# A change to a kernel

A Trainium2 kernel in raw Bass. Each change is traced through the code before it is run; then its result is given, and at the end why.

## The inputs

From the reference program:

~~~python
kernel_name = 'mk_macaron_d1_jaxref_r8_b4f904'
~~~

The reference program's inputs, by name, type and shape:

~~~text
L0_attn_u: float32 [8, 512, 128]
L0_attn_WA: float32 [128, 128]
L0_attn_WB: float32 [128, 128]
L0_attn_WAf: float32 [128, 128]
L0_attn_WBf: float32 [128, 128]
L0_attn_w1: float32 [1, 128]
L0_attn_w2: float32 [1, 128]
L0_attn_b: float32 [1]
L0_attn_Wc: float32 [1, 128]
L0_ffn_centroids: float32 [64, 128]
L0_ffn_expert_biases: float32 [64]
L0_ffn_Ws_up: float32 [128, 64]
L0_ffn_Ws_down: float32 [64, 128]
L0_ffn_W_up: float32 [64, 128, 64]
L0_ffn_W_down: float32 [64, 64, 128]
~~~

## The kernel

This version passes the check below.

~~~python
from contextlib import ExitStack
import concourse.bass as bass
from concourse import mybir
B, T, D = 8, 512, 128
E, F, TOPK = 64, 64, 8
P = 128
NB = T // P
R = P // E
NJ = F // R
NT = NJ + 1
RING = 5
SLOTS = -(-NT // RING) * RING
LAG = RING + 1
GRING = LAG + 1
ORING = 4
NLOW = (NT // 2 + 1, NT // 2)
AW = D + 2
AS = 256
NPIECE = 4
JP = NJ // NPIECE
NSPLIT = 8
JS = NJ // NSPLIT
VW = 3
LN_EPS = 1e-5
SUM_EPS = 1e-8
WARM_START, WARM_ROWS, WARM_ROUTE = 12, 3, 3
TAKEN = -3.0e38
class Phase:
    def __init__(self, p, q, at, prep=None, norm0=None, mid=None, norm2=None, keep=None, post=None, first=False, use=None):
        self.p, self.q, self.at, self.first, self.late = p, q, at, first, at.get("late")
        self.use = p // 2 if isinstance(p, int) else use
        self.steady_a, self.steady_b = prep is not None and post is not None, prep is not None and mid is not None and norm2 is None
        self.prep, self.norm0, self.mid, self.norm2, self.keep, self.post = prep, norm0, mid, norm2, keep, post
NORM0 = ("stat0", "aggr0", "rstd0", "norm0")
AT_FIRST = {
    "x_t": 15, "x_copy": 15, "x_split": 29, "aff": 18, "sig": 21, "bias": 19, "max": 21, "take": 21,
    "gate": 21, "sum": 21, "inv": 28, "cw_t": 33, "cw_copy": 33,
    "stat0": (7, 8), "aggr0": 8, "rstd0": 9, "norm0": (11, 12),
    "v": 11, "v_copy": 14, "wu_hi": (None, None, 2, 5, 8, 12, 16, 20),
    "wu_lo": (None, None, 5, 7, 11, 15, 19, 23), "wd_hi": (None, 3, 6, 10, 14, 18, 22, 24),
    "wd_lo": (None, 5, 9, 13, 17, 21, 25, 27),
    "late": 3,
}
AT_SECOND = {
    "x_t": 27, "x_copy": 27, "x_split": 28, "aff": 29, "sig": 30, "bias": 29, "max": 30, "take": 30,
    "gate": 30, "sum": 30, "inv": 34,
    "y_t": 5, "x1": 6, "stat1": (7, 7), "aggr1": 8, "rstd1": 8, "norm1": (9, 10), "xu": 11, "u_t": 14,
    "u_copy": 14, "attn": 17, "tanh": 18, "gamma": 16, "t1": 18, "x2": (19, 19),
    "stat2": (20, 21), "aggr2": 21, "rstd2": 22, "norm2": (23, 23),
    "y": 2,
    "stat0": (11, 12), "aggr0": 13, "rstd0": 13, "norm0": (15, 16),
    "keep": 26,
}
AT_THIRD = {
    "x_t": 4, "x_copy": 4, "x_split": 5, "aff": 7, "sig": 9, "bias": 8, "max": 9, "take": 9,
    "gate": 9, "sum": 9, "inv": 15, "cw_t": 19, "cw_copy": 19,
    "y_t": 6, "x1": 8, "stat1": (10, 12), "aggr1": 13, "rstd1": 14, "norm1": (16, 18), "xu": 19, "u_t": 22,
    "u_copy": 22, "attn": 25, "tanh": 25, "gamma": 25, "t1": 25, "x2": (27, 28),
    "stat2": (29, 30), "aggr2": 30, "rstd2": 31, "norm2": (33, 34),
    "late": 3,
}
AT_STEADY_A = {
    "x_t": 6, "x_copy": 6, "x_split": 9, "aff": 10, "sig": 13, "bias": 11, "max": 13, "take": 13,
    "gate": 13, "sum": 13, "inv": 21, "cw_t": 26, "cw_copy": 26,
    "y_t": 6,
    "stat0": (20, 22), "aggr0": 24, "rstd0": 25, "norm0": (28, 30),
    "y": 2, "out": 8, "keep": 11,
}
AT_STEADY_B = {
    "x_t": 1, "x_copy": 1, "x_split": 3, "aff": 6, "sig": 8, "bias": 7, "max": 8, "take": 8,
    "gate": 8, "sum": 8, "inv": 15, "cw_t": 19, "cw_copy": 19,
    "y_t": 6, "x1": 8, "stat1": (10, 12), "aggr1": 13, "rstd1": 14, "norm1": (16, 18), "xu": 19, "u_t": 22,
    "u_copy": 22, "attn": 25, "tanh": 25, "gamma": 25, "t1": 25, "x2": (27, 28),
    "stat2": (29, 30), "aggr2": 30, "rstd2": 31, "norm2": (33, 34),
    "y": 2,
}
AT_MID_PREP = {
    "x_t": 27, "x_copy": 27, "x_split": 28, "aff": 29, "sig": 30, "bias": 29, "max": 30, "take": 30,
    "gate": 30, "sum": 30, "inv": 34,
    "y_t": 5, "x1": 6, "stat1": (7, 7), "aggr1": 8, "rstd1": 8, "norm1": (9, 10), "xu": 11, "u_t": 14,
    "u_copy": 14, "attn": 17, "tanh": 18, "gamma": 16, "t1": 18, "x2": (19, 19),
    "stat2": (20, 21), "aggr2": 21, "rstd2": 22, "norm2": (23, 23),
    "y": 2,
}
AT_LAST = {
    "y_t": 4,
    "out": 4, "keep": 11, "late": 2,
}
def over_phases(eng, phase):
    phase(Phase(0, 0, AT_FIRST, prep=(0, 0, 1), norm0=1, first=True))
    phase(Phase(1, 1, AT_SECOND, mid=0, norm2=0, prep=(1, 2, 0), keep=0, norm0=2))
    phase(Phase(2, 0, AT_THIRD, prep=(1, 0, 2), mid=1))
    with eng.Fori(2, B - 1) as c:
        phase(Phase(2 * c - 1, 1, AT_STEADY_A, norm2=c - 1, post=c - 2, prep=(c, 2, c - 1), keep=c - 1, norm0=c + 1, use=c - 1))
        phase(Phase(2 * c, 0, AT_STEADY_B, prep=(c, 0, c + 1), mid=c, use=c))
    c = B - 1
    at = {k: v for k, v in AT_STEADY_A.items() if k not in NORM0}
    phase(Phase(2 * c - 1, 1, at, norm2=c - 1, post=c - 2, prep=(c, 2, c - 1), keep=c - 1))
    phase(Phase(2 * c, 0, AT_MID_PREP, mid=c, norm2=c, prep=(c, 2, c)))
    phase(Phase(2 * c + 1, 1, AT_LAST, post=c - 1, keep=c))
def build(nc, x, ident_in, cent_t, ebias, ws_up, ws_down, w_up, w_down, wb, wb_t, wbf, wbf_t, w1, w2, b_in, out):
    fp32, fp32r = mybir.dt.float32, mybir.dt.float32r
    ALU, ACT, AX = mybir.AluOpType, mybir.ActivationFunctionType, mybir.AxisListType
    ctx = ExitStack()
    with ctx:
        def sb(name, shape, dt=fp32):
            return ctx.enter_context(nc.sbuf_tensor(name, shape, dt))
        def sem(name):
            return ctx.enter_context(nc.semaphore(name))
        wu_raw, wd_raw = sb("wu_raw", [P, NJ, P]), sb("wd_raw", [P, NJ, P])
        wu_hi, wu_lo = sb("wu_hi", [P, NJ, P], fp32r), sb("wu_lo", [P, NJ, P], fp32r)
        wd_hi, wd_lo = sb("wd_hi", [P, NJ, P], fp32r), sb("wd_lo", [P, NJ, P], fp32r)
        SU, SD = 0, P
        A1, A2 = SD + D, SD + D + AW
        I1, I2 = A2 + AW, A2 + 2 * AW
        SW = I2 + AW
        sm_raw = sb("sm_raw", [P, SW])
        sm_hi, sm_lo = sb("sm_hi", [P, A1], fp32r), sb("sm_lo", [P, A1], fp32r)
        ce_raw = sb("ce_raw", [P, E])
        wb_sb, wbf_sb = sb("wb_sb", [P, P]), sb("wbf_sb", [P, P])
        ident = sb("ident", [P, P])
        bias_b = sb("bias_b", [P, E])
        b_col, b_half = sb("b_col", [P, 1]), sb("b_half", [P, 1])
        neg_half = sb("neg_half", [P, NB])
        x_raw = sb("x_raw", [P, T])
        x_hi = [sb(f"x_hi{q}", [P, T], fp32r) for q in range(2)]
        x_lo = [sb(f"x_lo{q}", [P, T], fp32r) for q in range(2)]
        cw = [sb(f"cw{q}", [P, T]) for q in range(2)]
        gated = sb("gated", [P, ORING, T])
        g_hi, g_lo = sb("g_hi", [P, GRING, T], fp32r), sb("g_lo", [P, GRING, T], fp32r)
        x_in, x_res = sb("x_in", [P, NB, D]), sb("x_res", [P, NB, D])
        x1, x2, x2_kept = sb("x1", [P, NB, D]), sb("x2", [P, NB, D]), sb("x2_kept", [P, NB, D])
        out_sb = sb("out_sb", [P, NB, D])
        normed = [sb(f"normed{k}", [P, NB, D]) for k in range(3)]
        xu = sb("xu", [P, NB, D])
        y_sb = sb("y_sb", [P, T])
        stats = [sb(f"stats{k}", [P, NB, 6]) for k in range(3)]
        mv = [sb(f"mv{k}", [P, NB, 2]) for k in range(3)]
        var_eps = [sb(f"var_eps{k}", [P, NB]) for k in range(3)]
        rstd = [sb(f"rstd{k}", [P, NB]) for k in range(3)]
        th, gamma = sb("th", [P, NB]), sb("gamma", [P, NB])
        u_mid = sb("u_mid", [P, T + 2])
        e0, e1 = sb("e0", [P, P]), sb("e1", [P, P])
        zeros_r = sb("zeros_r", [P, P], fp32r)
        sig, biased, taken = sb("sig", [P, NB, E]), sb("biased", [P, NB, E]), sb("taken", [P, NB, E])
        top = sb("top", [P, NB, TOPK])
        w_sel, w_dup = sb("w_sel", [P, NB, E + 1]), sb("w_dup", [P, NB, E, R])
        w_sum, w_inv = sb("w_sum", [P, NB]), sb("w_inv", [P, NB])
        up = [ctx.enter_context(nc.psum_tensor(f"up{i}", [P, T], fp32)) for i in range(RING)]
        y_ps = ctx.enter_context(nc.psum_tensor("y_ps", [P, T], fp32))
        side = ctx.enter_context(nc.psum_tensor("side", [P, 2 * T], fp32))
        side0, side1 = side[:, 0:T], side[:, T:2 * T]
        att = side[:, :].rearrange("p (n c) -> p n c", c=AS)
        aff = side1.rearrange("p (n d) -> p n d", n=NB)[:, :, 0:E]
        side_rows = [s.rearrange("p (n d) -> p n d", n=NB) for s in (side0, side1)]
        small_in = [sem(f"small_in{i}") for i in range(4)]
        wu_in, wd_in = [sem(f"wu_in{i}") for i in range(NPIECE)], [sem(f"wd_in{i}") for i in range(NPIECE)]
        consts_set, v_done, sm_hi_done, sm_lo_done = (sem(s) for s in ("consts_set", "v_done", "sm_hi_done", "sm_lo_done"))
        half_normed, half_turned = sem("half_normed"), sem("half_turned")
        v_copied, half_b_done = sem("v_copied"), sem("half_b_done")
        wu_hi_done, wd_hi_done = sem("wu_hi_done"), sem("wd_hi_done")
        wd_lo_done = [sem("wd_lo_done_vector"), sem("wd_lo_done_pool")]
        wu_lo_done = sem("wu_lo_done")
        up_done, silu_done, gate_done, hi_done = (sem(s) for s in ("up_done", "silu_done", "gate_done", "hi_done"))
        lo_done = [sem("lo_done_vector"), sem("lo_done_pool")]
        down_done, y_copied, y_turned = sem("down_done"), sem("y_copied"), sem("y_turned")
        x_in_done, x_res_done, out_stored = sem("x_in_done"), sem("x_res_done"), sem("out_stored")
        stat_done, mv_done = [sem(f"stat_done{k}") for k in range(3)], [sem(f"mv_done{k}") for k in range(3)]
        eps_done, rstd_done = [sem(f"eps_done{k}") for k in range(3)], [sem(f"rstd_done{k}") for k in range(3)]
        norm_done = [sem(f"norm_done{k}") for k in range(3)]
        def pair(name):
            return [sem(f"{name}{q}") for q in range(2)]
        x_turned, x_copied, x_hi_done, x_lo_done = pair("x_turned"), pair("x_copied"), pair("x_hi_done"), pair("x_lo_done")
        aff_done = pair("aff_done")
        sig_done, bias_done, top_done, taken_done = pair("sig_done"), pair("bias_done"), pair("top_done"), pair("taken_done")
        sel_done, sum_done, inv_done = pair("sel_done"), pair("sum_done"), pair("inv_done")
        first_dup_done = sem("first_dup_done")
        dup_done, cw_turned, cw_done = pair("dup_done"), pair("cw_turned"), pair("cw_done")
        x1_done, xu_done, u_turned, u_copied = (sem(s) for s in ("x1_done", "xu_done", "u_turned", "u_copied"))
        att_done, tanh_done, gamma_done, t1_done = (sem(s) for s in ("att_done", "tanh_done", "gamma_done", "t1_done"))
        x2_done, kept_done, out_done = sem("x2_done"), sem("kept_done"), sem("out_done")
        held, power_set = sem("held"), sem("power_set")
        norm_from = [x_in, x1, x2]
        norm_from_done = [None, x1_done, x2_done]
        def before(t):
            return (0, t) if t >= 0 else (1, t + SLOTS)
        def low_count(ph, t):
            back, t = before(t)
            return NLOW[t % 2] * (ph.p - back) + t // 2 + 1
        def halves(ph, name, t):
            at = ph.at.get(name, ())
            blocks = [n for h, a in enumerate(at) if a == t for n in range(h * NB // 2, (h + 1) * NB // 2)]
            return blocks, bool(blocks) and blocks[-1] == NB - 1
        def half(h, n):
            return slice(h * n // 2, (h + 1) * n // 2)
        def hold(eng, s, value):
            eng.wait_ge(s, value)
            if not isinstance(value, int):
                eng.sem_inc(held, 1)
        def rows(ap, n):
            return ap[:, n * P:(n + 1) * P]
        spread_operands = (w_dup[:, :, :, :], w_sel[:, :, 0:E].unsqueeze(3).to_broadcast([P, NB, E, R]),
                           w_inv[:, :].unsqueeze(2).unsqueeze(3).to_broadcast([P, NB, E, R]))
        block = ctx.enter_context(nc.Block())
        @block.sync
        def _(sp):
            def rows_of(dram, c):
                return dram[bass.ds(c, 1), :, :].rearrange("o (n p) d -> p (o n) d", p=P)
            def load_x(c, wait=True):
                if wait:
                    sp.wait_ge(norm_done[0], c)
                sp.dma_start(x_in[:, :, :], rows_of(x, c)).then_inc(x_in_done, 16)
            def load_res(c, wait=True):
                if wait:
                    sp.wait_ge(x1_done, c)
                sp.dma_start(x_res[:, :, :], rows_of(x, c)).then_inc(x_res_done, 16)
            def store(c):
                sp.wait_ge(out_done, c + 1)
                sp.dma_start(rows_of(out, c), out_sb[:, :, :]).then_inc(out_stored, 16)
            def load_pieces(i):
                js = slice(i * JP, (i + 1) * JP)
                sp.dma_start(wu_raw[:, js, :], w_up[:, js, :]).then_inc(wu_in[i], 16)
                sp.dma_start(wd_raw[:, js, :], w_down[:, js, :]).then_inc(wd_in[i], 16)
            load_x(0, wait=False)
            sp.dma_start(ce_raw[:, :], cent_t).then_inc(small_in[0], 16)
            sp.dma_start(ident[:, :], ident_in).then_inc(small_in[0], 16)
            sp.dma_start(bias_b[:, :], ebias.partition_broadcast(P)).then_inc(small_in[0], 16)
            for h in range(2):
                sp.dma_start(sm_raw[:, SU + h * F:SU + (h + 1) * F], ws_up).then_inc(small_in[1], 16)
                sp.dma_start(sm_raw[h * F:(h + 1) * F, SD:SD + D], ws_down).then_inc(small_in[1], 16)
            load_pieces(0)
            load_pieces(1)
            load_x(1)
            sp.dma_start(wb_sb[:, :], wb).then_inc(small_in[2], 16)
            sp.dma_start(wbf_sb[:, :], wbf).then_inc(small_in[2], 16)
            sp.dma_start(b_col[:, :], b_in.partition_broadcast(P)).then_inc(small_in[2], 16)
            sp.wait_ge(consts_set, 1)
            sp.dma_start(sm_raw[:, I1 + D:I1 + D + 1], w1).then_inc(small_in[2], 16)
            sp.dma_start(sm_raw[:, I2 + D:I2 + D + 1], w2).then_inc(small_in[2], 16)
            load_pieces(2)
            sp.dma_start(sm_raw[:, A1:A1 + D], wb_t).then_inc(small_in[3], 16)
            sp.dma_start(sm_raw[:, A2:A2 + D], wbf_t).then_inc(small_in[3], 16)
            sp.dma_start(sm_raw[:, I1:I1 + D], ident_in).then_inc(small_in[3], 16)
            sp.dma_start(sm_raw[:, I2:I2 + D], ident_in).then_inc(small_in[3], 16)
            load_pieces(3)
            load_res(0, wait=False)
            load_x(2)
            load_res(1)
            with sp.Fori(2, B - 1) as c:
                load_x(c + 1)
                store(c - 2)
                sp.wait_ge(out_stored, 16 * (c - 1))
                load_res(c)
            store(B - 3)
            sp.wait_ge(out_stored, 16 * (B - 2))
            load_res(B - 1)
            store(B - 2)
            for h in range(2):
                sp.wait_ge(out_done, B + h)
                sp.dma_start(rows_of(out, B - 1)[:, half(h, NB), :], out_sb[:, half(h, NB), :]).then_inc(out_stored, 16)
            sp.wait_ge(out_stored, 16 * (B + 1))
        @block.gpsimd
        def _(pool):
            def rstd_of(k, c):
                hold(pool, mv_done[k], c + 1)
                nc.gpsimd.tensor_scalar_add(var_eps[k][:, :], mv[k][:, :, 1], LN_EPS).then_inc(eps_done[k], 1)
                pool.wait_ge(eps_done[k], c + 1)
                nc.gpsimd.tensor_tensor(rstd[k][:, :], var_eps[k][:, :], neg_half[:, :], ALU.pow).then_inc(rstd_done[k], 1)
            def x_split(q, n):
                hold(pool, x_copied[q], n + 1)
                nc.gpsimd.tensor_copy(x_hi[q][:, :], x_raw[:, :]).then_inc(x_hi_done[q], 1)
                pool.wait_ge(x_hi_done[q], n + 1)
                nc.gpsimd.tensor_tensor(x_lo[q][:, :], x_raw[:, :], x_hi[q][:, :].bitcast(fp32),
                                        ALU.subtract).then_inc(x_lo_done[q], 1)
            def low_part(ph, t):
                i = t % GRING
                pool.wait_ge(hi_done, NT * ph.p + t + 1)
                nc.gpsimd.tensor_tensor(g_lo[:, i, :], gated[:, t // 2 % ORING, :], g_hi[:, i, :].bitcast(fp32),
                                        ALU.subtract).then_inc(lo_done[1], 1)
            def split_up(i):
                js = slice(i * JS, (i + 1) * JS)
                pool.wait_ge(wu_hi_done, i + 1)
                nc.gpsimd.tensor_tensor(wu_lo[:, js, :], wu_raw[:, js, :], wu_hi[:, js, :].bitcast(fp32),
                                        ALU.subtract).then_inc(wu_lo_done, 1)
            def split_down(i):
                js = slice(i * JS, (i + 1) * JS)
                pool.wait_ge(wd_hi_done, i + 1)
                nc.gpsimd.tensor_tensor(wd_lo[:, js, :], wd_raw[:, js, :], wd_hi[:, js, :].bitcast(fp32),
                                        ALU.subtract).then_inc(wd_lo_done[1], 1)
            def phase(ph):
                for t in range(SLOTS):
                    if (t - 1) % 2 and 0 < t <= NT:
                        low_part(ph, t - 1)
                    if t in ph.at.get("wu_lo", ()):
                        split_up(ph.at["wu_lo"].index(t))
                    if t in ph.at.get("wd_lo", ())[VW:]:
                        split_down(ph.at["wd_lo"].index(t))
                    for k, c in ((0, ph.norm0), (1, ph.mid), (2, ph.mid)):
                        if ph.at.get(f"rstd{k}") == t:
                            rstd_of(k, c)
                    if ph.at.get("xu") == t:
                        pool.wait_ge(norm_done[1], ph.mid + 1)
                        nc.gpsimd.tensor_tensor(xu[:, :, :], x1[:, :, :], normed[1][:, :, :], ALU.add).then_inc(xu_done, 1)
                    if ph.at.get("gamma") == t:
                        hold(pool, tanh_done, ph.mid + 1)
                        nc.gpsimd.tensor_scalar(gamma[:, :], th[:, :], 0.5, 0.5, ALU.mult, ALU.add).then_inc(gamma_done, 1)
                    if ph.at.get("keep") == t:
                        if ph.post is not None:
                            pool.wait_ge(out_done, ph.post + 1)
                        hold(pool, x2_done, ph.keep + 1)
                        nc.gpsimd.tensor_copy(x2_kept[:, :, :], x2[:, :, :]).then_inc(kept_done, 1)
                    if ph.at.get("x_split") == t:
                        x_split(1 - ph.q, ph.prep[0])
            nc.gpsimd.memset(neg_half[:, :], -0.5).then_inc(power_set, 1)
            pool.wait_ge(power_set, 1)
            rstd_of(0, 0)
            pool.wait_ge(sm_hi_done, 1)
            nc.gpsimd.tensor_tensor(sm_lo[:, :], sm_raw[:, 0:A1], sm_hi[:, :].bitcast(fp32), ALU.subtract).then_inc(sm_lo_done, 1)
            split_up(0)
            split_up(1)
            over_phases(pool, phase)
        @block.scalar
        def _(act):
            def x_copy(q, n):
                act.wait_ge(x_turned[q], n + 1)
                nc.scalar.copy(x_raw[:, :], side1).then_inc(x_copied[q], 1)
            def sigmoid(q, n):
                act.wait_ge(bias_done[q], n + 1)
                nc.scalar.activation(sig[:, :, :], aff, ACT.Sigmoid).then_inc(sig_done[q], 1)
            def cw_copy(q, n):
                act.wait_ge(cw_turned[q], n + 1)
                nc.scalar.copy(cw[q][:, :], side0).then_inc(cw_done[q], 1)
            def silu(ph, t):
                i = t % RING
                act.wait_ge(up_done, NT * ph.p + t + 1)
                nc.scalar.activation(up[i][:, :], up[i][:, :], ACT.Silu).then_inc(silu_done, 1)
            def high_part(ph, t):
                if t > 0:
                    act.wait_ge(gate_done, NJ * ph.p + t)
                else:
                    act.wait_ge(silu_done, NT * ph.p + t + 1)
                src = gated[:, t // 2 % ORING, :] if t % 2 else up[t % RING][:, :]
                nc.scalar.copy(g_hi[:, t % GRING, :], src).then_inc(hi_done, 1)
            def y_copy(p):
                act.wait_ge(down_done, NT * p)
                act.wait_ge(y_turned, p - 1)
                nc.scalar.copy(y_sb[:, :], y_ps[:, :]).then_inc(y_copied, 1)
            def u_copy(c):
                act.wait_ge(u_turned, c + 1)
                nc.scalar.copy(u_mid[:, 1:T], side1[:, 1:T])
                nc.scalar.copy(e0[:, 0:1], side1[:, 0:1])
                nc.scalar.copy(e1[:, P - 1:P], side1[:, T - 1:T]).then_inc(u_copied, 1)
            def phase(ph):
                if ph.late is not None:
                    for t in range(ph.late + 1):
                        silu(ph, t)
                        if t == 1:
                            high_part(ph, 0)
                    cw_copy(ph.q, ph.use)
                    if not ph.first:
                        y_copy(ph.p)
                for t in range(SLOTS):
                    if t < NT and (ph.late is None or t > ph.late):
                        silu(ph, t)
                    if t <= NT and t > (ph.late is not None):
                        high_part(ph, t - 1)
                    if t in ph.at.get("wu_hi", ()):
                        split_up(ph.at["wu_hi"].index(t))
                    if t in ph.at.get("wd_hi", ()):
                        split_down(ph.at["wd_hi"].index(t))
                    if ph.at.get("y") == t:
                        y_copy(ph.p)
                    if ph.at.get("x_copy") == t:
                        x_copy(1 - ph.q, ph.prep[0])
                    if ph.at.get("sig") == t:
                        sigmoid(1 - ph.q, ph.prep[0])
                    if ph.at.get("cw_copy") == t:
                        cw_copy(1 - ph.q, ph.prep[0])
                    if ph.at.get("u_copy") == t:
                        u_copy(ph.mid)
                    if ph.at.get("tanh") == t:
                        act.wait_ge(att_done, ph.mid + 1)
                        nc.scalar.activation(th[:, :].unsqueeze(2), att[:, :, D:D + 1], ACT.Tanh, bias=b_half[:, :],
                                             scale=0.5).then_inc(tanh_done, 1)
            def split_up(i):
                js = slice(i * JS, (i + 1) * JS)
                act.wait_ge(wu_in[i * NPIECE // NSPLIT], 16)
                nc.scalar.copy(wu_hi[:, js, :], wu_raw[:, js, :]).then_inc(wu_hi_done, 1)
            def split_down(i):
                js = slice(i * JS, (i + 1) * JS)
                act.wait_ge(wd_in[i * NPIECE // NSPLIT], 16)
                nc.scalar.copy(wd_hi[:, js, :], wd_raw[:, js, :]).then_inc(wd_hi_done, 1)
            act.wait_ge(power_set, 1)
            nc.scalar.activation(th[:, :], neg_half[:, :], ACT.Sigmoid)
            act.wait_ge(small_in[1], 64)
            nc.scalar.copy(sm_hi[:, :], sm_raw[:, 0:A1]).then_inc(sm_hi_done, 1)
            act.wait_ge(half_turned, 1)
            nc.scalar.copy(x_raw[:, half(0, T)], side0[:, half(0, T)])
            act.wait_ge(x_turned[0], 1)
            nc.scalar.copy(x_raw[:, half(1, T)], side1[:, half(1, T)]).then_inc(x_copied[0], 1)
            split_up(0)
            split_up(1)
            split_down(0)
            sigmoid(0, 0)
            over_phases(act, phase)
            for h in range(2):
                act.wait_ge(down_done, 2 * B * NT)
                act.wait_ge(y_turned, 2 * B - 1)
                nc.scalar.copy(y_sb[:, half(h, T)], y_ps[:, half(h, T)]).then_inc(y_copied, 1)
        @block.vector
        def _(dve):
            def stat(k, c, blocks=range(NB), last=True):
                if k == 0:
                    dve.wait_ge(x_in_done, 16 * (c + 1))
                else:
                    dve.wait_ge(norm_from_done[k], c + 1)
                for n in blocks:
                    made = nc.vector.bn_stats(stats[k][:, n, :], norm_from[k][:, n, :])
                if last:
                    made.then_inc(stat_done[k], 1)
            def aggr(k, c):
                hold(dve, stat_done[k], c + 1)
                for n in range(NB):
                    last = nc.vector.bn_aggr(mv[k][:, n, :], stats[k][:, n, :])
                last.then_inc(mv_done[k], 1)
            def norm(k, c, blocks=range(NB), last=True, part=None):
                dve.wait_ge(rstd_done[k], c + 1)
                for n in blocks:
                    made = nc.vector.tensor_scalar(normed[k][:, n, :], norm_from[k][:, n, :], mv[k][:, n, 0:1],
                                                   rstd[k][:, n:n + 1], ALU.subtract, ALU.mult)
                if last:
                    made.then_inc(norm_done[k], 1)
                elif part is not None:
                    made.then_inc(part, 1)
            def add_bias(q, n):
                dve.wait_ge(aff_done[q], n + 1)
                nc.vector.tensor_tensor(biased[:, :, :], aff, bias_b[:, :].unsqueeze(1).to_broadcast([P, NB, E]),
                                        ALU.add).then_inc(bias_done[q], 1)
            def find_top(q, n):
                hold(dve, bias_done[q], n + 1)
                for m in range(NB):
                    last = nc.vector.max(top[:, m, :], biased[:, m, :])
                last.then_inc(top_done[q], 1)
            def take_top(q, n):
                hold(dve, top_done[q], n + 1)
                for m in range(NB):
                    last = nc.vector.match_replace(taken[:, m, :], top[:, m, :], biased[:, m, :], TAKEN)
                last.then_inc(taken_done[q], 1)
            def select(q, n):
                dve.wait_ge(sig_done[q], n + 1)
                dve.wait_ge(taken_done[q], n + 1)
                nc.vector.scalar_tensor_tensor(w_sel[:, :, 0:E], taken[:, :, :], TAKEN, sig[:, :, :],
                                               ALU.is_equal, ALU.mult).then_inc(sel_done[q], 1)
            def sum_up(q, n):
                dve.wait_ge(sel_done[q], n + 1)
                nc.vector.reduce_sum(w_sum[:, :], w_sel[:, :, :], axis=AX.X).then_inc(sum_done[q], 1)
            def invert(q, n):
                dve.wait_ge(sum_done[q], n + 1)
                nc.vector.reciprocal(w_inv[:, :], w_sum[:, :]).then_inc(inv_done[q], 1)
            def spread(q, n):
                dve.wait_ge(inv_done[q], n + 1)
                nc.vector.tensor_tensor(*spread_operands, ALU.mult).then_inc(dup_done[q], 1)
            def gate(ph, t):
                i = t % RING
                dve.wait_ge(silu_done, NT * ph.p + t + 1)
                nc.vector.tensor_tensor(gated[:, t // 2 % ORING, :] if t % 2 else up[i][:, :], up[i][:, :], cw[ph.q][:, :],
                                        ALU.mult).then_inc(gate_done, 1)
            def low_part(ph, t):
                i = t % GRING
                ps, lo = (slice(0, P), g_lo) if t > 0 else (slice(F, P), g_hi)
                dve.wait_ge(hi_done, NT * ph.p + t + 1)
                nc.vector.tensor_tensor(lo[ps, i, :], up[t % RING][ps, :], g_hi[ps, i, :].bitcast(fp32),
                                        ALU.subtract).then_inc(lo_done[0], 1)
            def split_low(lo, raw, hi, i, made, done):
                js = slice(i * JS, (i + 1) * JS)
                dve.wait_ge(made, i + 1)
                nc.vector.tensor_tensor(lo[:, js, :], raw[:, js, :], hi[:, js, :].bitcast(fp32),
                                        ALU.subtract).then_inc(done, 1)
            def last_sum(p, c):
                dve.wait_ge(y_turned, p)
                dve.wait_ge(kept_done, c + 1)
                nc.vector.scalar_tensor_tensor(out_sb[:, :, :], side_rows[0], 0.5, x2_kept[:, :, :],
                                               ALU.mult, ALU.add).then_inc(out_done, 1)
            def phase(ph):
                q = 1 - ph.q
                n = ph.prep[0] if ph.prep else None
                for t in range(SLOTS):
                    if t == 1:
                        low_part(ph, 0)
                        dve.wait_ge(cw_done[ph.q], ph.use + 1)
                    if 0 < t < NT:
                        gate(ph, t)
                    if t % 2 and 1 < t <= NT:
                        low_part(ph, t - 1)
                    if t in ph.at.get("wd_lo", ())[:VW]:
                        split_low(wd_lo, wd_raw, wd_hi, ph.at["wd_lo"].index(t), wd_hi_done, wd_lo_done[0])
                    if ph.at.get("v_copy") == t:
                        dve.wait_ge(small_in[2], 80)
                        nc.vector.tensor_scalar_mul(b_half[:, :], b_col[:, :], 0.5).then_inc(half_b_done, 1)
                        dve.wait_ge(v_done, 1)
                        nc.vector.tensor_copy(sm_raw[:, A1 + D:A1 + AW], side0[:, 256:258]).then_inc(v_copied, 1)
                        nc.vector.tensor_copy(sm_raw[:, A2 + D:A2 + AW], side0[:, 258:260]).then_inc(v_copied, 1)
                    for k, c in ((0, ph.norm0), (1, ph.mid), (2, ph.mid)):
                        blocks, last = halves(ph, f"stat{k}", t)
                        if blocks:
                            stat(k, c, blocks, last)
                        if ph.at.get(f"aggr{k}") == t:
                            aggr(k, c)
                        blocks, last = halves(ph, f"norm{k}", t)
                        if blocks:
                            norm(k, c, blocks, last)
                    for name, step in (("bias", add_bias), ("max", find_top), ("take", take_top), ("gate", select), ("sum", sum_up), ("inv", invert),
                                       ("inv", spread)):
                        if ph.at.get(name) == t:
                            step(q, n)
                    if ph.at.get("x1") == t:
                        dve.wait_ge(y_turned, ph.p)
                        dve.wait_ge(x_res_done, 16 * (ph.mid + 1))
                        nc.vector.scalar_tensor_tensor(x1[:, :, :], side_rows[0], 0.5, x_res[:, :, :],
                                                       ALU.mult, ALU.add).then_inc(x1_done, 1)
                    if ph.at.get("t1") == t:
                        dve.wait_ge(tanh_done, ph.mid + 1)
                        nc.vector.tensor_tensor(att[:, :, 0:D], att[:, :, 0:D], normed[1][:, :, :],
                                                ALU.subtract).then_inc(t1_done, 1)
                    blocks, last = halves(ph, "x2", t)
                    if blocks:
                        dve.wait_ge(t1_done, ph.mid + 1)
                        dve.wait_ge(gamma_done, ph.mid + 1)
                        dve.wait_ge(xu_done, ph.mid + 1)
                        dve.wait_ge(kept_done, ph.mid)
                        for m in blocks:
                            made = nc.vector.scalar_tensor_tensor(x2[:, m, :], att[:, m, 0:D], gamma[:, m:m + 1], xu[:, m, :],
                                                                  ALU.mult, ALU.add)
                        if last:
                            made.then_inc(x2_done, 1)
                    if ph.at.get("out") == t:
                        last_sum(ph.p, ph.post)
            nc.vector.memset(sm_raw[:, I1 + D:I1 + AW], 0.0)
            nc.vector.memset(sm_raw[:, I2 + D:I2 + AW], 0.0)
            nc.vector.memset(u_mid[:, 0:1], 0.0)
            nc.vector.memset(u_mid[:, T:T + 2], 0.0)
            nc.vector.memset(g_hi[:, 0, :].bitcast(fp32), 0.0)
            nc.vector.memset(zeros_r[:, :].bitcast(fp32), 0.0)
            for edge in (e0, e1):
                last = nc.vector.memset(edge[:, :], 0.0)
            last.then_inc(consts_set, 1)
            stat(0, 0)
            aggr(0, 0)
            nc.vector.memset(w_sel[:, :, E:E + 1], SUM_EPS)
            norm(0, 0, range(0, NB // 2), False, half_normed)
            norm(0, 0, range(NB // 2, NB))
            dve.wait_ge(x_copied[0], 1)
            nc.vector.tensor_copy(x_hi[0][:, :], x_raw[:, :]).then_inc(x_hi_done[0], 1)
            dve.wait_ge(x_hi_done[0], 1)
            nc.vector.tensor_tensor(x_lo[0][:, :], x_raw[:, :], x_hi[0][:, :].bitcast(fp32), ALU.subtract).then_inc(x_lo_done[0], 1)
            add_bias(0, 0)
            find_top(0, 0)
            take_top(0, 0)
            select(0, 0)
            sum_up(0, 0)
            invert(0, 0)
            dve.wait_ge(inv_done[0], 1)
            nc.vector.tensor_tensor(*spread_operands, ALU.mult).then_inc(first_dup_done, 1)
            split_low(wd_lo, wd_raw, wd_hi, 0, wd_hi_done, wd_lo_done[0])
            over_phases(dve, phase)
            dve.wait_ge(out_stored, 16 * (B - 1))
            dve.wait_ge(kept_done, B)
            for h in range(2):
                dve.wait_ge(y_turned, 2 * B + h)
                nc.vector.scalar_tensor_tensor(out_sb[:, half(h, NB), :], side_rows[h][:, half(h, NB), :], 0.5,
                                               x2_kept[:, half(h, NB), :], ALU.mult, ALU.add).then_inc(out_done, 1)
        @block.tensor
        def _(pe):
            def keep_busy(n, o, a, b):
                for _ in range(n):
                    nc.tensor.matmul(o, a, b, start=True, stop=True)
            def split_product(o, a, b, start, stop):
                nc.tensor.matmul(o, a[0], b[0], start=start, stop=False)
                nc.tensor.matmul(o, a[0], b[1], start=False, stop=False)
                return nc.tensor.matmul(o, a[1], b[0], start=False, stop=stop)
            def small(a, b):
                return sm_hi[:, a:b], sm_lo[:, a:b]
            def turn(dst, src):
                for n in range(NB):
                    last = nc.tensor.transpose(rows(dst, n), src(n), ident[:, :])
                return last
            def turn_x(q, n, k, c):
                pe.wait_ge(norm_done[k], c + 1)
                turn(side1, lambda m: normed[k][:, m, :]).then_inc(x_turned[q], 1)
            def affinities(q, n):
                pe.wait_ge(x_copied[q], n + 1)
                for m in range(NB):
                    last = nc.tensor.matmul(aff[:, m, :], rows(x_raw, m), ce_raw[:, :], start=True, stop=True)
                last.then_inc(aff_done[q], 1)
            def turn_cw(q, n, first=False):
                if first:
                    pe.wait_ge(first_dup_done, 1)
                else:
                    pe.wait_ge(dup_done[q], n + 1 - (q == 0))
                turn(side0, lambda m: w_dup[:, m, :, :].rearrange("p e r -> p (e r)")).then_inc(cw_turned[q], 1)
            def turn_y(p):
                pe.wait_ge(y_copied, p)
                turn(side0, lambda m: rows(y_sb, m)).then_inc(y_turned, 1)
            def attention(c):
                pe.wait_ge(u_copied, c + 1)
                for m in range(NB):
                    o, a = att[:, m, 0:AW], m * P
                    edge = m in (0, NB - 1)
                    nc.tensor.matmul(o, u_mid[:, a:a + P], sm_raw[:, A1:A1 + AW], start=True, stop=False)
                    last = nc.tensor.matmul(o, u_mid[:, a + 1:a + 1 + P], sm_raw[:, A2:A2 + AW], start=False, stop=not edge)
                    if m == 0:
                        last = nc.tensor.matmul(o, e0[:, :], sm_raw[:, I1:I1 + AW], start=False, stop=True)
                    if m == NB - 1:
                        last = nc.tensor.matmul(o, e1[:, :], sm_raw[:, I2:I2 + AW], start=False, stop=True)
                last.then_inc(att_done, 1)
            def up_product(ph, t):
                q, o = ph.q, up[t % RING]
                w = (wu_hi[:, t - 1, :], wu_lo[:, t - 1, :]) if t > 0 else small(SU, SU + P)
                split_product(o[:, :], w, (x_hi[q][:, :], x_lo[q][:, :]), True, True).then_inc(up_done, 1)
            def down_product(ph, t):
                made, t = low_count(ph, t), before(t)[1]
                pe.wait_ge(lo_done[t % 2], made)
                i = t % GRING
                if t > 0:
                    last = split_product(y_ps[:, :], (wd_hi[:, t - 1, :], wd_lo[:, t - 1, :]), (g_hi[:, i, :], g_lo[:, i, :]),
                                         False, t == NT - 1)
                else:
                    nc.tensor.matmul(y_ps[:, :], sm_hi[:, SD:SD + D], g_hi[:, i, :], start=True, stop=False)
                    last = nc.tensor.matmul(y_ps[:, :], sm_lo[:, SD:SD + D], g_hi[:, i, :], start=False, stop=False)
                last.then_inc(down_done, 1)
            def free_bank(ph, t):
                back, tile = before(t)
                if tile % 2:
                    pe.wait_ge(gate_done, NJ * (ph.p - back) + tile)
                else:
                    pe.wait_ge(lo_done[0], low_count(ph, t))
            def phase(ph):
                q = 1 - ph.q
                for t in range(SLOTS):
                    if ph.first and t > LAG and (t - LAG - 1) % JS == 0 and t - LAG < NT:
                        i = (t - LAG - 1) // JS
                        pe.wait_ge(wd_lo_done[i >= VW], i + 1 - VW * (i >= VW))
                    if before(t - LAG)[1] < NT and not (ph.first and t < LAG):
                        if t == LAG:
                            pe.wait_ge(y_copied, ph.p)
                        down_product(ph, t - LAG)
                    if ph.first and 0 < t < NT and (t - 1) % JS == 0:
                        i = (t - 1) // JS
                        pe.wait_ge(wu_lo_done, i + 1)
                    if ph.first and t == 0:
                        pe.wait_ge(sm_lo_done, 1)
                    if ph.first and t == NJ:
                        pe.wait_ge(small_in[3], 64)
                    if t == 0:
                        pe.wait_ge(x_lo_done[ph.q], ph.use + 1)
                    if t < NT and before(t - RING)[1] < NT and not (ph.first and t < RING):
                        free_bank(ph, t - RING)
                    if t < NT:
                        up_product(ph, t)
                    if ph.late == t:
                        if ph.first:
                            keep_busy(WARM_ROUTE, side0, wu_hi[:, 0, :], wu_hi[:, 0:NB, :])
                        turn_cw(ph.q, ph.use, ph.first)
                    if ph.at.get("v") == t:
                        pe.wait_ge(small_in[2], 80)
                        pe.wait_ge(cw_done[0], 1)
                        nc.tensor.matmul(side0[:, 256:258], wb_sb[:, :], sm_raw[:, I1 + D:I1 + AW], start=True, stop=True)
                        nc.tensor.matmul(side0[:, 258:260], wbf_sb[:, :], sm_raw[:, I2 + D:I2 + AW], start=True, stop=True).then_inc(v_done, 1)
                    if ph.at.get("x_t") == t:
                        turn_x(q, *ph.prep)
                    if ph.at.get("aff") == t:
                        affinities(q, ph.prep[0])
                    if ph.at.get("y_t") == t:
                        if ph.steady_a:
                            pe.wait_ge(x2_done, ph.norm2 + 1)
                        else:
                            pe.wait_ge(cw_done[ph.q], ph.use + 1)
                        turn_y(ph.p)
                    if ph.at.get("cw_t") == t:
                        if ph.steady_a:
                            pe.wait_ge(out_done, ph.post + 1)
                        if ph.first:
                            pe.wait_ge(v_copied, 2)
                        turn_cw(q, ph.prep[0])
                    if ph.at.get("u_t") == t:
                        if ph.steady_b:
                            pe.wait_ge(sig_done[q], ph.prep[0] + 1)
                        pe.wait_ge(norm_done[1], ph.mid + 1)
                        turn(side1, lambda m: normed[1][:, m, :]).then_inc(u_turned, 1)
                    if ph.at.get("attn") == t:
                        if ph.steady_b:
                            pe.wait_ge(cw_done[q], ph.prep[0] + 1)
                        attention(ph.mid)
            pe.wait_ge(consts_set, 1)
            keep_busy(WARM_START, y_ps[:, :], zeros_r[:, :], g_hi[:, 0, :])
            pe.wait_ge(small_in[0], 48)
            for h in range(2):
                if h == 0:
                    pe.wait_ge(half_normed, 1)
                else:
                    pe.wait_ge(norm_done[0], 1)
                for m in range(h * NB // 2, (h + 1) * NB // 2):
                    last = nc.tensor.transpose(rows((side0, side1)[h], m), normed[0][:, m, :], ident[:, :])
                last.then_inc(half_turned if h == 0 else x_turned[0], 1)
            keep_busy(WARM_ROWS, y_ps[:, :], zeros_r[:, :], g_hi[:, 0, :])
            affinities(0, 0)
            over_phases(pe, phase)
            for t in range(SLOTS - LAG, NT):
                down_product(Phase(2 * B - 1, 1, {}), t)
            pe.wait_ge(out_done, B - 1)
            for h in range(2):
                pe.wait_ge(y_copied, 2 * B + h)
                for m in range(h * NB // 2, (h + 1) * NB // 2):
                    last = nc.tensor.transpose(rows((side0, side1)[h], m), rows(y_sb, m), ident[:, :])
                last.then_inc(y_turned, 1)
def kernel(L0_attn_u, L0_attn_WA, L0_attn_WB, L0_attn_WAf, L0_attn_WBf, L0_attn_w1, L0_attn_w2, L0_attn_b, L0_attn_Wc,
           L0_ffn_centroids, L0_ffn_expert_biases, L0_ffn_Ws_up, L0_ffn_Ws_down, L0_ffn_W_up, L0_ffn_W_down):
    import numpy as np
    import concourse.bacc as bacc
    from concourse.bass_utils import run_bass_kernel_spmd
    def lay(a):
        return np.ascontiguousarray(a)
    WB, WBf = np.asarray(L0_attn_WB), np.asarray(L0_attn_WBf)
    w_up = np.asarray(L0_ffn_W_up).reshape(E, D, NJ, R).transpose(1, 2, 0, 3).reshape(D, NJ, P)
    w_down = np.asarray(L0_ffn_W_down).reshape(E, NJ, R, D).transpose(0, 2, 1, 3).reshape(P, NJ, D)
    arrays = {
        "x": lay(L0_attn_u), "ident": np.eye(P, dtype=np.float32), "cent_t": lay(np.asarray(L0_ffn_centroids).T),
        "ebias": lay(L0_ffn_expert_biases), "ws_up": lay(L0_ffn_Ws_up), "ws_down": lay(L0_ffn_Ws_down),
        "w_up": lay(w_up), "w_down": lay(w_down), "wb": lay(WB), "wb_t": lay(WB.T), "wbf": lay(WBf), "wbf_t": lay(WBf.T),
        "w1": lay(np.asarray(L0_attn_w1).reshape(D, 1)), "w2": lay(np.asarray(L0_attn_w2).reshape(D, 1)),
        "b": lay(L0_attn_b),
    }
    nc = bacc.Bacc("TRN2", target_bir_lowering=False, num_devices=1)
    args = [nc.dram_tensor(f"in_{k}", a.shape, mybir.dt.from_np(a.dtype), kind="ExternalInput").ap() for k, a in arrays.items()]
    out = nc.dram_tensor("out_0", (B, T, D), mybir.dt.float32, kind="ExternalOutput").ap()
    build(nc, *args, out)
    r = run_bass_kernel_spmd(nc, [{f"in_{k}": a for k, a in arrays.items()}], core_ids=[0])
    return r.results[0]["out_0"]
~~~

## The check

Each version is built for the chip and then run in the instruction-level simulator with its race detector on. The run must end, and the outputs must be finite and agree with the reference within bounds. A version can fail by a data race, a semaphore race, a deadlock, NaN or inf, wrong values, a read of memory that it has not written, or a refusal by the build. The simulator fills memory that was never written with NaN and refuses most reads of bytes that still belong to an earlier tile. The race detector takes semaphore waits and drains, with what follows from them, as order. Queue order serves between TensorE's matmuls and transposes, except in the row-tile case below; on another engine it does not order a compute instruction's write after an earlier compute instruction's read, whatever the distance. It also counts as data races, when nothing orders them, two engines on one PSUM bank and 32-partition quadrant, reads included; two matmuls from different row tiles of one tiling mode into one bank and quadrant; and two Pool instructions in which different Q7 cores both read or both write the same 16 partitions, the cores being counted from each operand's start partition. A wait on an engine's compute instruction covers its earlier compute instructions. Most reads of SBUF or PSUM bytes last written under another tensor's name are refused, padding included.

## Change 1, to the kernel above

~~~diff
--- before.py
+++ after.py
@@ -33,31 +33,31 @@
         self.prep, self.norm0, self.mid, self.norm2, self.keep, self.post = prep, norm0, mid, norm2, keep, post
 NORM0 = ("stat0", "aggr0", "rstd0", "norm0")
 AT_FIRST = {
-    "x_t": 15, "x_copy": 15, "x_split": 29, "aff": 18, "sig": 21, "bias": 19, "max": 21, "take": 21,
-    "gate": 21, "sum": 21, "inv": 28, "cw_t": 33, "cw_copy": 33,
-    "stat0": (7, 8), "aggr0": 8, "rstd0": 9, "norm0": (11, 12),
+    "x_t": 17, "x_copy": 17, "x_split": 29, "x_low": 31, "aff": 20, "sig": 22, "bias": 20, "max": 22, "take": 22,
+    "gate": 22, "sum": 22, "inv": 29, "cw_t": 34, "cw_copy": 34,
+    "stat0": (7, 8), "aggr0": 8, "rstd0": 9, "norm0": (11, 11),
     "v": 11, "v_copy": 14, "wu_hi": (None, None, 2, 5, 8, 12, 16, 20),
     "wu_lo": (None, None, 5, 7, 11, 15, 19, 23), "wd_hi": (None, 3, 6, 10, 14, 18, 22, 24),
     "wd_lo": (None, 5, 9, 13, 17, 21, 25, 27),
     "late": 3,
 }
 AT_SECOND = {
-    "x_t": 27, "x_copy": 27, "x_split": 28, "aff": 29, "sig": 30, "bias": 29, "max": 30, "take": 30,
-    "gate": 30, "sum": 30, "inv": 34,
-    "y_t": 5, "x1": 6, "stat1": (7, 7), "aggr1": 8, "rstd1": 8, "norm1": (9, 10), "xu": 11, "u_t": 14,
-    "u_copy": 14, "attn": 17, "tanh": 18, "gamma": 16, "t1": 18, "x2": (19, 19),
-    "stat2": (20, 21), "aggr2": 21, "rstd2": 22, "norm2": (23, 23),
+    "y_t": 5, "x1": 4, "stat1": (4, 5), "aggr1": 5, "rstd1": 6, "norm1": (7, 8), "xu": 9, "u_t": 11,
+    "u_copy": 11, "attn": 13, "tanh": 13, "gamma": 14, "t1": 13, "x2": (14, 14),
+    "stat2": (15, 16), "aggr2": 16, "rstd2": 17, "norm2": (18, 18),
+    "x_t": 21, "x_copy": 21, "x_split": 23, "aff": 24, "sig": 25, "bias": 23, "max": 25, "take": 25,
+    "gate": 25, "sum": 25, "inv": 31, "cw_t": 34, "cw_copy": 34,
     "y": 2,
-    "stat0": (11, 12), "aggr0": 13, "rstd0": 13, "norm0": (15, 16),
+    "stat0": (27, 28), "aggr0": 29, "rstd0": 30, "norm0": (33, 34),
     "keep": 26,
 }
 AT_THIRD = {
     "x_t": 4, "x_copy": 4, "x_split": 5, "aff": 7, "sig": 9, "bias": 8, "max": 9, "take": 9,
-    "gate": 9, "sum": 9, "inv": 15, "cw_t": 19, "cw_copy": 19,
+    "gate": 9, "sum": 9, "inv": 15, "cw_t": 22, "cw_copy": 22,
     "y_t": 6, "x1": 8, "stat1": (10, 12), "aggr1": 13, "rstd1": 14, "norm1": (16, 18), "xu": 19, "u_t": 22,
-    "u_copy": 22, "attn": 25, "tanh": 25, "gamma": 25, "t1": 25, "x2": (27, 28),
+    "u_copy": 22, "attn": 26, "tanh": 26, "gamma": 26, "t1": 26, "x2": (27, 28),
     "stat2": (29, 30), "aggr2": 30, "rstd2": 31, "norm2": (33, 34),
-    "late": 3,
+    "y": 2,
 }
 AT_STEADY_A = {
     "x_t": 6, "x_copy": 6, "x_split": 9, "aff": 10, "sig": 13, "bias": 11, "max": 13, "take": 13,
@@ -68,23 +68,22 @@
 }
 AT_STEADY_B = {
     "x_t": 1, "x_copy": 1, "x_split": 3, "aff": 6, "sig": 8, "bias": 7, "max": 8, "take": 8,
-    "gate": 8, "sum": 8, "inv": 15, "cw_t": 19, "cw_copy": 19,
+    "gate": 8, "sum": 8, "inv": 15, "cw_t": 22, "cw_copy": 22,
     "y_t": 6, "x1": 8, "stat1": (10, 12), "aggr1": 13, "rstd1": 14, "norm1": (16, 18), "xu": 19, "u_t": 22,
-    "u_copy": 22, "attn": 25, "tanh": 25, "gamma": 25, "t1": 25, "x2": (27, 28),
+    "u_copy": 22, "attn": 26, "tanh": 26, "gamma": 26, "t1": 26, "x2": (27, 28),
     "stat2": (29, 30), "aggr2": 30, "rstd2": 31, "norm2": (33, 34),
     "y": 2,
 }
 AT_MID_PREP = {
-    "x_t": 27, "x_copy": 27, "x_split": 28, "aff": 29, "sig": 30, "bias": 29, "max": 30, "take": 30,
-    "gate": 30, "sum": 30, "inv": 34,
-    "y_t": 5, "x1": 6, "stat1": (7, 7), "aggr1": 8, "rstd1": 8, "norm1": (9, 10), "xu": 11, "u_t": 14,
-    "u_copy": 14, "attn": 17, "tanh": 18, "gamma": 16, "t1": 18, "x2": (19, 19),
-    "stat2": (20, 21), "aggr2": 21, "rstd2": 22, "norm2": (23, 23),
+    "y_t": 5, "x1": 4, "stat1": (4, 5), "aggr1": 5, "rstd1": 6, "norm1": (7, 8), "xu": 9, "u_t": 11,
+    "u_copy": 11, "attn": 13, "tanh": 13, "gamma": 14, "t1": 13, "x2": (14, 14),
+    "stat2": (15, 16), "aggr2": 16, "rstd2": 17, "norm2": (18, 18),
+    "x_t": 21, "x_copy": 21, "x_split": 23, "aff": 24, "sig": 25, "bias": 23, "max": 25, "take": 25,
+    "gate": 25, "sum": 25, "inv": 31, "cw_t": 34, "cw_copy": 34,
     "y": 2,
 }
 AT_LAST = {
-    "y_t": 4,
-    "out": 4, "keep": 11, "late": 2,
+    "y": 2, "y_t": 5, "out": 5, "keep": 11,
 }
 def over_phases(eng, phase):
     phase(Phase(0, 0, AT_FIRST, prep=(0, 0, 1), norm0=1, first=True))
@@ -142,7 +141,7 @@
         u_mid = sb("u_mid", [P, T + 2])
         e0, e1 = sb("e0", [P, P]), sb("e1", [P, P])
         zeros_r = sb("zeros_r", [P, P], fp32r)
-        sig, biased, taken = sb("sig", [P, NB, E]), sb("biased", [P, NB, E]), sb("taken", [P, NB, E])
+        biased, taken = sb("biased", [P, NB, E]), sb("taken", [P, NB, E])
         top = sb("top", [P, NB, TOPK])
         w_sel, w_dup = sb("w_sel", [P, NB, E + 1]), sb("w_dup", [P, NB, E, R])
         w_sum, w_inv = sb("w_sum", [P, NB]), sb("w_inv", [P, NB])
@@ -151,7 +150,7 @@
         side = ctx.enter_context(nc.psum_tensor("side", [P, 2 * T], fp32))
         side0, side1 = side[:, 0:T], side[:, T:2 * T]
         att = side[:, :].rearrange("p (n c) -> p n c", c=AS)
-        aff = side1.rearrange("p (n d) -> p n d", n=NB)[:, :, 0:E]
+        aff, sig = (side1.rearrange("p (n d) -> p n d", n=NB)[:, :, k * E:(k + 1) * E] for k in range(2))
         side_rows = [s.rearrange("p (n d) -> p n d", n=NB) for s in (side0, side1)]
         small_in = [sem(f"small_in{i}") for i in range(4)]
         wu_in, wd_in = [sem(f"wu_in{i}") for i in range(NPIECE)], [sem(f"wd_in{i}") for i in range(NPIECE)]
@@ -266,9 +265,10 @@
                 nc.gpsimd.tensor_scalar_add(var_eps[k][:, :], mv[k][:, :, 1], LN_EPS).then_inc(eps_done[k], 1)
                 pool.wait_ge(eps_done[k], c + 1)
                 nc.gpsimd.tensor_tensor(rstd[k][:, :], var_eps[k][:, :], neg_half[:, :], ALU.pow).then_inc(rstd_done[k], 1)
-            def x_split(q, n):
+            def x_high(q, n):
                 hold(pool, x_copied[q], n + 1)
                 nc.gpsimd.tensor_copy(x_hi[q][:, :], x_raw[:, :]).then_inc(x_hi_done[q], 1)
+            def x_low(q, n):
                 pool.wait_ge(x_hi_done[q], n + 1)
                 nc.gpsimd.tensor_tensor(x_lo[q][:, :], x_raw[:, :], x_hi[q][:, :].bitcast(fp32),
                                         ALU.subtract).then_inc(x_lo_done[q], 1)
@@ -310,11 +310,14 @@
                         hold(pool, x2_done, ph.keep + 1)
                         nc.gpsimd.tensor_copy(x2_kept[:, :, :], x2[:, :, :]).then_inc(kept_done, 1)
                     if ph.at.get("x_split") == t:
-                        x_split(1 - ph.q, ph.prep[0])
+                        x_high(1 - ph.q, ph.prep[0])
+                    if ph.at.get("x_low", ph.at.get("x_split")) == t:
+                        x_low(1 - ph.q, ph.prep[0])
             nc.gpsimd.memset(neg_half[:, :], -0.5).then_inc(power_set, 1)
             pool.wait_ge(power_set, 1)
             rstd_of(0, 0)
             pool.wait_ge(sm_hi_done, 1)
+            pool.wait_ge(norm_done[0], 1)
             nc.gpsimd.tensor_tensor(sm_lo[:, :], sm_raw[:, 0:A1], sm_hi[:, :].bitcast(fp32), ALU.subtract).then_inc(sm_lo_done, 1)
             split_up(0)
             split_up(1)
@@ -326,7 +329,7 @@
                 nc.scalar.copy(x_raw[:, :], side1).then_inc(x_copied[q], 1)
             def sigmoid(q, n):
                 act.wait_ge(bias_done[q], n + 1)
-                nc.scalar.activation(sig[:, :, :], aff, ACT.Sigmoid).then_inc(sig_done[q], 1)
+                nc.scalar.activation(sig, aff, ACT.Sigmoid).then_inc(sig_done[q], 1)
             def cw_copy(q, n):
                 act.wait_ge(cw_turned[q], n + 1)
                 nc.scalar.copy(cw[q][:, :], side0).then_inc(cw_done[q], 1)
@@ -449,7 +452,7 @@
             def select(q, n):
                 dve.wait_ge(sig_done[q], n + 1)
                 dve.wait_ge(taken_done[q], n + 1)
-                nc.vector.scalar_tensor_tensor(w_sel[:, :, 0:E], taken[:, :, :], TAKEN, sig[:, :, :],
+                nc.vector.scalar_tensor_tensor(w_sel[:, :, 0:E], taken[:, :, :], TAKEN, sig,
                                                ALU.is_equal, ALU.mult).then_inc(sel_done[q], 1)
             def sum_up(q, n):
                 dve.wait_ge(sel_done[q], n + 1)
@@ -684,7 +687,7 @@
                         turn_cw(q, ph.prep[0])
                     if ph.at.get("u_t") == t:
                         if ph.steady_b:
-                            pe.wait_ge(sig_done[q], ph.prep[0] + 1)
+                            pe.wait_ge(sel_done[q], ph.prep[0] + 1)
                         pe.wait_ge(norm_done[1], ph.mid + 1)
                         turn(side1, lambda m: normed[1][:, m, :]).then_inc(u_turned, 1)
                     if ph.at.get("attn") == t:
~~~

### Trace

1. Hunks in order.
- AT_FIRST: moves x_t, x_copy, aff, sig, bias, max, take, gate, sum, inv, cw_t, cw_copy; adds x_low at 31; norm0 becomes (11, 11).
- AT_SECOND: reorders mid and prep slots; x1 moves 6 to 4, stat1 (7, 7) to (4, 5), y_t stays 5; adds cw_t and cw_copy at 34; moves stat0, aggr0, rstd0, norm0.
- AT_THIRD: cw at 22, attn to t1 at 26; late replaced by "y": 2.
- AT_STEADY_B: cw 22, attn group 26.
- AT_MID_PREP: same slots as AT_SECOND without stat0, aggr0, rstd0, norm0 and keep.
- AT_LAST: late dropped; y 2, y_t 5, out 5.
- sig leaves SBUF and becomes columns 64:128 of each 128-column row group of side1 (PSUM).
- Pool: x_split divides into x_high and x_low; sm_lo gains a wait on norm_done[0].
- sigmoid and select take sig as an AP; the u_t wait becomes sel_done.

2. Constants: NJ = 64 // 2 = 32, NT = 33, SLOTS = 35, LAG = 6. Slots run t = 0..34, so 34 is reachable for cw_t.

3. AT_FIRST. Phase 0 has prep=(0, 0, 1), so q = 1, n = 0. turn_x at 17 writes side1. Does it overtake the first select, which now reads side1? At t = 3 the PE runs turn_cw with first=True, waiting on first_dup_done, and the vector queue issues that after select(0, 0) and sum_up. The read is covered. norm0 (11, 11) gives blocks 0..3 at t = 11 with last true, so norm_done[0] reaches 2; the PE waits for that at 17.

4. x_low. x_high at 29 waits x_copied[1] >= 1 and increments x_hi_done[1]; x_low at 31 waits x_hi_done[1] >= 1. x_raw is next overwritten in phase 1 at x_copy 21, after x_turned[0], which the PE issues after its t = 0 wait on x_lo_done[1]. In the other tables `ph.at.get("x_low", ph.at.get("x_split"))` falls back to the same slot. For phase 15 both are None, which never equals t.

5. sig in PSUM. select reads taken from SBUF and sig from PSUM, a single PSUM tensor input, which the Trainium skill's PSUM page allows. The ScalarE write is 4-byte. ScalarE's sigmoid waits bias_done, so add_bias is done reading the bank; select waits sig_done. Between them the routing steps on DVE are max and match_replace, on SBUF only, and nothing else DVE issues there touches side1. In steady_b phases u_t writes side1 next, and its wait is now sel_done[q] >= prep[0] + 1, which select increments. In phase 1 the u_t at 11 follows the phase 0 turn_cw wait on dup_done[1], later than select.

6. AT_SECOND, the vector queue, phase 1 (p = 1, mid = 0, norm2 = 0). In the program x1 is issued by `if ph.at.get("x1") == t:`, which stands below the loop `for k, c in ((0, ph.norm0), (1, ph.mid), (2, ph.mid)):`. Within one t, then, stat, aggr and norm come first, next the routing steps, and x1 afterwards.

7. Question: which comes first at t = 4, the first half of stat1 or x1? `halves(ph, "stat1", 4)` with at = (4, 5): h = 0 has a = 4, so blocks = [0, 1] and last is false. The blocks are non-empty, so `stat(k, c, blocks, last)` runs with k = 1, c = 0. It takes the else branch: `dve.wait_ge(norm_from_done[k], c + 1)`, that is x1_done >= 1, since `norm_from_done = [None, x1_done, x2_done]`.

8. Who increments x1_done? Only the scalar_tensor_tensor under `ph.at.get("x1") == t`, with `.then_inc(x1_done, 1)`. In phase 0 mid is None and AT_FIRST has no x1 key, so the semaphore is 0 when phase 1 begins. The single x1 of phase 1 is later in the same vector program, behind the wait at t = 4. Vector instructions after a blocked wait are not issued, so the value stays 0 and the wait never passes. In the old table x1 was 6 and stat1 (7, 7), so x1 had been issued one slot before.

9. Does the y_t slot rescue or alter this? turn_y at PE t = 5 only raises y_turned, which x1 needs; it does not touch x1_done. Taken separately, x1 at 4 against y_t at 5 would not be a cycle: PE t = 5 needs free_bank(0), lo_done[0] from DVE t = 1, and y_copied from ACT t = 2. The self-wait is the stop.

10. Does the hang precede anything else? Before it, DVE reaches phase 1 t = 4 with gate(4) issued. The other queues then run out: ACT's high_part(5) needs gate_done for tile 5, which never comes; SP's load_res(1) waits x1_done >= 1 as well, and load_x(2) precedes it. The PE stalls on later free_bank waits. No other program can release x1_done, on any schedule.

11. AT_MID_PREP repeats it: x1 4, stat1 (4, 5) in phase 14 with mid = 7 would wait x1_done >= 8 when only 7 have been issued. AT_THIRD and AT_STEADY_B keep x1 8, stat1 (10, 12), so they are fine.

12. Remaining places. In AT_SECOND stat2 (15, 16) follows x2 at 14, so the same ordering trap is absent there. turn_cw in phase 1 waits dup_done[0] >= 1 (n = 1, q = 0), met by the inv slot 31; cw_done[0] then reaches 2, which phase 2 asks for with use = 1. In AT_LAST, y_t at 5 asks cw_done[1] >= 8, supplied by phase 14's cw_copy; out at 5 waits y_turned >= 15, with PE t = 5 not depending on DVE beyond t = 1. sm_lo's new wait on norm_done[0] >= 1 depends on rstd_of(0, 0), issued before it on Pool, so no cycle.

13. Weighing. The new PSUM sig is ordered by bias_done, sig_done and sel_done. The vector queue's wait on its own unissued x1 in phase 1 is certain on every schedule and comes in the second phase. The forecast is a deadlock, the vector engine stopped at x1_done >= 1.

Verdict before the run: it deadlocks (chance of passing: 2 in 100).

### Result

The version deadlocked.

~~~text
DeadlockException: Deadlock detected!
simulate(): machine quiescent with 66 timeline(s) still parked — deadlock:
  core 0 I-213: parked on SemWait { wait: SyncWait { sync_type: semaphore, id: 128, ant_name: Some("hi_done"), wait_mode: sem_ge_imm, wait_value: Some(39), wait_reg: None }, receive_overhead_ns: 35 }
  core 0 I-2306: parked on SemWait { wait: SyncWait { sync_type: semaphore, id: 183, ant_name: Some("x1_done"), wait_mode: sem_ge_imm, wait_value: Some(1), wait_reg: None }, receive_overhead_ns: 7 }
[cut]
~~~

## Trying a fix

Steps 7 and 8 found this fault: I-2306's wait for `x1_done` at least 1 is the vector queue's own stop in phase 1, and I-213's wait for `hi_done` at least 39 is likely a dependent of it. Step 11's `AT_MID_PREP` repeats the slip and is mended too.

~~~diff
--- before.py
+++ after.py
@@ -43,5 +43,5 @@
 }
 AT_SECOND = {
-    "y_t": 5, "x1": 4, "stat1": (4, 5), "aggr1": 5, "rstd1": 6, "norm1": (7, 8), "xu": 9, "u_t": 11,
+    "y_t": 5, "x1": 4, "stat1": (5, 5), "aggr1": 5, "rstd1": 6, "norm1": (7, 8), "xu": 9, "u_t": 11,
     "u_copy": 11, "attn": 13, "tanh": 13, "gamma": 14, "t1": 13, "x2": (14, 14),
     "stat2": (15, 16), "aggr2": 16, "rstd2": 17, "norm2": (18, 18),
@@ -76,5 +76,5 @@
 }
 AT_MID_PREP = {
-    "y_t": 5, "x1": 4, "stat1": (4, 5), "aggr1": 5, "rstd1": 6, "norm1": (7, 8), "xu": 9, "u_t": 11,
+    "y_t": 5, "x1": 4, "stat1": (5, 5), "aggr1": 5, "rstd1": 6, "norm1": (7, 8), "xu": 9, "u_t": 11,
     "u_copy": 11, "attn": 13, "tanh": 13, "gamma": 14, "t1": 13, "x2": (14, 14),
     "stat2": (15, 16), "aggr2": 16, "rstd2": 17, "norm2": (18, 18),
~~~

With `stat1` at (5, 5), all four blocks follow the `x1` of slot 4, and `aggr1` at 5 still follows them in the same slot. `x1` needs the PE's slot 5, which needs DVE only up to slot 1. No counts or space change. The risk is a race the deadlock hid, mainly in the PSUM `sig` or the moved slots; the later waits appear to order those, so a pass is likely. Chance of passing: 85 in 100.

The patched version passed the check.

The run confirms that with `stat1` at (5, 5) the vector queue no longer stops before its own `x1`, and that the deadlock hid no second fault the check finds. The patched version was not run on a chip. The patch cures the fault and keeps the change, giving up only the first half of `stat1` at slot 4. By the code, issuing `x1` above the loop over `stat{k}` would also remove the self-wait and keep (4, 5). The `AT_MID_PREP` hunk was not tested alone.

## Why change 1 failed

The rule comes from the code: one engine's program cannot wait for a semaphore count that only a later instruction of that program can supply. The passing kernel kept it by slots alone: x1 at 6 and stat1 at (7, 7) put x1 a slot earlier, so the order of the blocks in `phase` did not matter.

A chip would hang too: the Trainium skill's overview gives each engine its own instruction stream, synchronized only through semaphores, and its hang page names unsatisfiable waits as a cause.

The trace in hindsight. The forecast was right. Steps 6 to 8 decided it: stat1 is issued ahead of x1 within a slot, and x1_done has no other increment. Step 10's starved `high_part(5)` fits the hi_done value: 33 + 5 + 1 = 39, a wait that Pool's `low_part` for tile 5 would make.

Step 11's repeat in AT_MID_PREP was never reached in the failing version; the patched version moves stat1 to (5, 5) there too, so it has no such fault. The pass also settles for the check, not for the chip, step 9's view that x1 at 4 against y_t at 5 is no cycle, and the ordering of sig in PSUM.

To carry over. When a slot table moves a producer and its consumer into the same slot of one engine, read the order of the `if` blocks in that engine's loop body: a consumer's wait written above the producer's increment can never be met if nothing else supplies the count it asks for.
